# A change to a kernel

A Trainium2 kernel in raw Bass. Each change is traced through the code before it is run; then its result is given, and at the end why.

## The inputs

From the reference program:

~~~python
kernel_name = 'mk_prb_d1_jaxref_r8_148c53'
~~~

The reference program's inputs, by name, type and shape:

~~~text
L0_attn_x: float32 [8, 256, 256]
L0_attn_w_qkv: float32 [768, 256]
L0_attn_b_qkv: float32 [768]
L0_attn_w_o: float32 [256, 256]
L0_attn_b_o: float32 [256]
L0_ffn_gate_w: float32 [64, 256]
L0_ffn_w_gate_up: float32 [64, 352, 256]
L0_ffn_w_down: float32 [64, 256, 176]
L0_ffn_ws_gate_up: float32 [704, 256]
L0_ffn_ws_down: float32 [256, 352]
~~~

## The kernel

This version passes the check below. Parts that the changes do not touch are left out, as marked.

~~~python
import concourse.bass as bass
from concourse import mybir
def block_kernel(nc, x, gate, wqkv, bqk, bvo, wo, wsgu, wsd, wgu, wd, out):
    f32, f32r, bf16, i32, u32 = (mybir.dt.float32, mybir.dt.float32r, mybir.dt.bfloat16,
                                 mybir.dt.int32, mybir.dt.uint32)
    ALU = mybir.AluOpType
    ACT = mybir.ActivationFunctionType
    AX = mybir.AxisListType
    P = 128
    TOK, D = x.shape
    TILES = TOK // P
    B = 8
    SEQ = TOK // B
    H, HD = 16, 16
    DC = D // P
    E = gate.shape[2]
    K = 6
    F = 176
    FH = F // 2
    FS = 2 * F
    SC = -(-FS // P)
    SH = wsd.shape[0]
# ... lines 23 to 27 left out
    OVT = (TOK * K) // P
    ROW = 272
    C_IDX, C_W, C_TOK = D, D + K, D + 2 * K
# ... lines 31 to 42 left out
    def sb(name, shape, dt, at=None):
        n = 2 if dt == bf16 else 4
        for s in shape[1:]:
            n *= s
        where = place[0] if at is None else at[0]
        t = nc.alloc_sbuf_tensor_at(name, shape, dt, offset=where, align_bytes=32)
        if at is None:
            place[0] += (n + 31) // 32 * 32
            assert place[0] <= nc.sbuf_usable_end, (name, place[0])
        else:
            at[0] += (n + 31) // 32 * 32
            assert at[0] <= at[1], (name, at)
        return t
# ... lines 56 to 60 left out
    def within(r, skip=0):
        return [r[0] + skip, r[0] + r[1]]
    ident = sb("ident", [P, P], f32)
    before = sb("before", [P, P], bf16)
# ... lines 65 to 68 left out
    bv = sb("bv", [33, D], f32)
    bv2 = sb("bv2", [33, D], f32r)
# ... lines 71 to 75 left out
    posi = sb("posi", [P, TILES * K], i32)
# ... lines 77 to 81 left out
    wtmp = sb("wtmp", [P, 2, K], f32)
    ids = sb("ids", [P, 4, 2], i32)
    masksum = sb("masksum", [P, E], bf16)
    ovc = sb("ovc", [P, 2, E], f32)
    base = sb("base", [P, TILES, D], f32)
    r_xe = region(TILES * ROW * 4)
    XE = sb("XE", [P, TILES, ROW], f32, within(r_xe))
    r_xt = region(2 * DC * TOK * 4)
    a = within(r_xt)
    XH = sb("XH", [P, DC, TOK], f32r, a)
    XL = sb("XL", [P, DC, TOK], f32r, a)
# ... lines 93 to 102 stand in the diff
    EX = [sb(f"EX{s}", [P, 4, 2 * SEQ], f32, within(r_ws[s], O_SGU * 4)) for s in range(2)]
    a = within(r_raw)
# ... lines 105 to 112 stand in the diff
    QS, KS = [], []
    for s in range(3):
        QS.append(sb(f"QS{s}", [P, 8, SEQ], f32r, a))
        KS.append(sb(f"KS{s}", [P, 8, SEQ], f32r, a))
    LT = sb("LT", [E, TOK], f32, within(r_qk, 2 * 8 * SEQ * 4))
    a = within(r_qk, 2 * 2 * 8 * SEQ * 4)
    sgS = sb("sgS", [P, 2, FS], f32, a)
    aS = sb("aS", [P, 2, SC * SH], f32, a)
    aSTH = sb("aSTH", [SH, 2, SC * P], f32r, a)
    aSTL = sb("aSTL", [SH, 2, SC * P], f32r, a)
# ... lines 123 to 125 left out
    a = within(r_at)
# ... lines 127 to 130 left out
    a = within(r_at)
    oh = sb("oh", [P, TILES * K, E], bf16, a)
    fill = sb("fill", [P, 2, ROW], f32, a)
    bo = sb("bo", [P, D], f32, a)
    a = within(r_xt)
# ... lines 136 to 139 left out
    a = within(r_xe)
# ... lines 141 to 143 left out
    a = within(r_qk)
# ... lines 145 to 153 left out
    ov_y = sb("ov_y", [P, D], f32, a)
    ov_c = sb("ov_c", [P, 4], f32, a)
    ov_id = sb("ov_id", [P, 2], i32, a)
    ov_cmp = sb("ov_cmp", [P, OVT, E], f32, within(r_xt))
    ov_e = sb("ov_e", [P, OVT], f32, within(r_xe))
    ov_ei = sb("ov_ei", [P, OVT], i32, within(r_xe, OVT * 4 + 32))
    PB = [nc.alloc_psum_tensor(f"bank{i}", [P, 512], f32) for i in range(8)]
    S_B, T_B, OT_B, A_B = (0, 1), (2, 3), (4, 7), (5, 6)
    RT_B = S_B + OT_B
    GT = TILES // 4
# ... lines 164 to 170 stand in the diff
    pchain = sem("pool_chain")
    wsh_ok, wsl_ok, wsl2_ok = sem("static_hi_ok"), sem("qkv_lo_ok"), sem("other_lo_ok")
    lt_full, lt_ok = sem("logitsT_full"), sem("logitsT_ok")
    run_ok, prod_ok, prod_free = sem("ranks_ok"), sem("rank_product_ok"), sem("rank_product_used")
    rank_read, oh_ok, mask_ok, tile_ranks_ok = (sem("rank_base_read"), sem("onehot_ok"), sem("mask_ok"),
                                                sem("tile_ranks_ok"))
    a_full, a_hi, a_free = sem("a_full"), sem("a_hi"), sem("a_free")
    lg_full, lg_ok, dlt_ok, ex_ok = sem("logits_full"), sem("logits_ok"), sem("delta_ok"), sem("exp_ok")
    sum_ok = sem("masksum_ok")
    route_ok, fill_in, fill_free = sem("route_ok"), sem("fill_in"), sem("fill_free")
# ... lines 181 to 184 left out
    q_full, k_full, bv_hi, bv_ok = sem("q_full"), sem("k_full"), sem("bv_high"), sem("bv_split")
    q_in, k_in = [sem(f"q_in{s}") for s in range(3)], [sem(f"k_in{s}") for s in range(3)]
# ... lines 187 to 257 left out
    IDENT_OK, FILL_OK, CONSTS = 1, 2, 3
# ... lines 259 to 264 left out
    def maxima_move(eng, hb):
        eng.wait_ge(m_ok, hb + 1)
        b, half = divmod(hb, 2)
        for par in range(2):
            lo = 64 * par + 3 * HD
            eng.dma_start(raw32(QS[b % 3][lo:lo + 1, 4 * half:4 * half + 4, :]), raw32(mTs[par:HH:2, :]))\
               .then_inc(m_in[b % 3], 16)
    def load_w(sp, c, i, e):
        if e is None:
            sp.wait_ge(gu_split, BODY * i + (c - 3))
            sp.wait_ge(wd_split, BODY * i + (c - 3))
        elif e == 0:
            sp.wait_ge(route_ok, 1)
        o = c % 4 * WN
        if e is None:
# ... lines 280 to 282 left out
        sp.dma_start(raw[:, o:o + GO], sg_.rearrange("a p n -> (a p) n")).then_inc(w_in[c % 4], 16)
        sp.dma_start(raw[0:FH, o + GO:o + WN], sd_.rearrange("a p n -> (a p) n")).then_inc(w_in[c % 4], 16)
    def load_rows(sp, c, i, e):
        if e is None:
            sp.wait_ge(xt_full, BODY * i + (c - 3))
            sp.wait_ge(wcol_ok, BODY * i + (c - 3))
            src = xs_d[bass.ds((BODY * i + c) * SLOTS, SLOTS), :]
        else:
            if e == 0:
                sp.wait_ge(scat_in, 16 * TILES * K)
            src = xs_d[e * SLOTS:(e + 1) * SLOTS, :]
        sp.dma_start(xin[:, c % 4, :, :], src.rearrange("(j p) n -> p j n", p=P)).then_inc(r_in[c % 4], 16)
    block_cm = nc.Block()
    block = block_cm.__enter__()
    @block.sync
# ... lines 298 to 309 stand in the diff
        FILLS = 16
        per = E // FILLS
        xs_v = xs_d[0:REG, :].rearrange("(e j p) c -> p e j c", j=2, p=P)
        def fill_part(i):
            for e in range(per * i, per * i + per):
                sp.dma_start(xs_v[:, e, :, :], fill[:, :, :]).then_inc(fill_in, 16)
        def zero_sums(n):
            for r in range(SUM_FILLS):
                sp.dma_start(sums[n][r * SLOTS:(r + 1) * SLOTS, :].rearrange("(j p) c -> p j c", p=P),
                             fill[:, :, 0:D]).then_inc(fill_in, 16)
        def qk_move(b):
            s = b % 3
            if b == 0:
                sp.wait_ge(const_ok, CONSTS)
            if b == 2:
                sp.wait_ge(a_full, USE[("sY", TILES - 1)] + 1)
                for row in ONES_ROWS:
                    sp.dma_start(raw32(KS[2][row:row + 1, :, :]), raw32(KS[0][row:row + 1, :, :]))\
                      .then_inc(ones_in, 16)
            if b >= 3:
# ... lines 330 to 336 stand in the diff
                        lo = 64 * par + HD * r
                        sp.dma_start(raw32(dst[lo:lo + HD, :, :]),
                                     raw32(stg[part][64 * par:64 * par + 64, :, :]))\
                          .then_inc(landed, 16)
        sp.wait_ge(const_ok, FILL_OK)
        sp.dma_start(out[TOK:TOK + SPARE, :].rearrange("(j p) c -> p j c", p=P), fill[:, :, 0:D])\
          .then_inc(out_w, 16)
        for b in range(2):
            for i in range(6 * b, 6 * b + 6):
                fill_part(i)
            qk_move(b)
        for i in range(12, FILLS):
            fill_part(i)
        for n in range(1, CHAINS):
# ... lines 351 to 357 stand in the diff
            if b == B - 1:
                for e in range(4):
                    load_rows(sp, e, 0, e)
            if b >= 1:
                sp.wait_ge(base_ok, b)
                sp.dma_start(out_v[:, 2 * b - 2:2 * b, :], base[:, 2 * b - 2:2 * b, :]).then_inc(out_w, 16)
            if b + 3 < B:
                qk_move(b + 3)
            elif 2 * b + 3 < 2 * B:
                maxima_move(sp, 2 * b + 3)
# ... lines 368 to 380 left out
        with sp.If(over > 0):
            sp.wait_ge(ov_e_ok, 1)
            with sp.Fori(0, OVT, 1) as j:
                with sp.If(over > j):
                    e = sp.value_load(ov_ei[0:1, bass.ds(j, 1)], min_val=0, max_val=E - 1)
                    sp.wait_ge(ov_w, j + 1)
                    sp.dma_start(raw[:, 0:GO], wgu[bass.ds(e, 1), :, :].rearrange("a p n -> (a p) n"))\
                      .then_inc(ov_in, 16)
                    sp.dma_start(raw[0:FH, GO:WN], wd[bass.ds(e, 1), :, :].rearrange("a p n -> (a p) n"))\
# ... lines 390 to 394 left out
    def _(pool):
# ... lines 396 to 401 left out
        pool.affine_select(out=ident[:, :], in_=ident[:, :], compare_op=ALU.not_equal, fill=1.0,
                           base=0, pattern=[[-1, P]], channel_multiplier=1).then_inc(const_ok, 1)
        link(pool.memset(fill[:, :, :], 0.0))
        pool.iota(fill[:, :, C_TOK:C_TOK + 1].bitcast(i32), pattern=[[P, 2], [0, 1]], base=TOK,
                  channel_multiplier=1).then_inc(const_ok, 1)
# ... lines 407 to 411 left out
                                base=0, pattern=[[1, P]], channel_multiplier=-1))
        link(pool.iota(iota_e[:, :], pattern=[[1, E]], base=0, channel_multiplier=0,
                       allow_small_or_imprecise_dtypes=True))
        link(pool.iota(ecur[:, :], pattern=[[1, 4]], base=-4, channel_multiplier=0,
                       allow_small_or_imprecise_dtypes=True))
        link(pool.memset(XE[:, :, C_TOK + 1:ROW], 0.0))
        link(pool.iota(XE[:, :, C_TOK:C_TOK + 1].bitcast(i32), pattern=[[P, TILES], [0, 1]], base=0,
                       channel_multiplier=1))
        link(pool.memset(aS[:, :, FS:SC * SH], 0.0))
# ... lines 421 to 434 stand in the diff
            pool.wait_ge(oh_ok, g + 1)
            acc = mask_v[:, 0, t, :]
            for k in range(1, K):
                add = pool.tensor_tensor(mask[:, t, :], acc, mask_v[:, k, t, :], ALU.add)
                acc = mask[:, t, :]
                if k < K - 1:
                    link(add)
            add.then_inc(mask_ok, 1)
        pool.wait_ge(rank_read, 1)
        for t in range(1, TILES):
            link(pool.tensor_tensor(run[:, t, :], run[:, t - 1, :], mask[:, t - 1, :], ALU.add))
        pool.sem_inc(tile_ranks_ok, 1)
        for g in range(TILES // 2):
# ... lines 448 to 450 left out
            pool.tensor_tensor(
                prod[:, g % 2, :, :].rearrange("p (t k) e -> p t k e", k=K),
                oh[:, 2 * g * K:2 * (g + 1) * K, :].rearrange("p (t k) e -> p t k e", k=K),
                run[:, 2 * g:2 * g + 2, :].rearrange("p t (a e) -> p t a e", a=1)
                .broadcast_to([P, 2, K, E]), ALU.mult).then_inc(prod_ok, 1)
# ... lines 456 to 462 left out
        pool.sem_inc(fill_free, 1)
        pool.wait_ge(fill_in, 16 * FILL_DMAS)
        def scatter(first, n):
            for i in range(first, first + n):
                pool.indirect_dma_start(xs_d, bass.IndirectOffsetOnAxis(ap=posi[:, i:i + 1], axis=0),
                                        XE[:, i // K, :], None).then_inc(scat_in, 16)
        BEFORE_Q, BEFORE_K = 8, 4
        for b in range(3, B):
            for s, before_it, ready, staged in ((1, BEFORE_Q, q_full, stg_q), (3, BEFORE_K, k_full, stg_k)):
# ... lines 472 to 474 left out
                pool.tensor_tensor(stg[s][:, :, :], full[:, :, :], raw32(stg[s - 1][:, :, :]), ALU.subtract)\
                    .then_inc(staged, 1)
        first = (BEFORE_Q + BEFORE_K) * (B - 3)
        scatter(first, TILES * K - first)
        pool.sem_inc(y_free, 1)
        def add(i, c):
# ... lines 481 to 485 left out
            else:
                pool.wait_ge(added[n], 32 * (BODY // CHAINS) * i + 32 * (c // CHAINS))
                pool.sem_inc(y_free, 1)
# ... lines 489 to 503 left out
        pool.sem_inc(y_free, CHAINS)
        over = pool.value_load(nov_i[0:1, 0:1], min_val=0, max_val=OVT)
        with pool.If(over > 0):
            pool.sem_inc(ov_w, 1)
            with pool.Fori(0, OVT, 1) as j:
                with pool.If(over > j):
                    pool.wait_ge(ov_y_ok, j + 1)
                    pool.sem_inc(pchain, 1)
# ... lines 512 to 514 left out
                pool.sem_inc(ov_w, 1)
# ... lines 516 to 519 left out
    def _(pe):
# ... lines 521 to 524 left out
        def claim(u):
            if USE[u] >= 2:
# ... lines 527 to 529 left out
                elif kind == "v":
# ... lines 531 to 534 left out
        def xt_tiles(i):
            pe.wait_ge(xn_ok, 2 * i + 2)
            bk = claim(("xt", i))
            for c in range(DC):
                for j in range(2):
                    last = pe.transpose(bk[:, (2 * c + j) * P:(2 * c + j + 1) * P],
                                        in_=XE[:, 2 * i + j, c * P:(c + 1) * P], identity=ident[:, :])
            last.then_inc(a_full, 1)
        def project(which, b):
            u = (which, b)
            bk = claim(u)
            col = 0 if which == "q" else D
            for k in range(2):
                for c in range(DC):
                    last = product(bk[:, k * SEQ:(k + 1) * SEQ],
                                   static(WSH, O_QKV, c, 3 * D, col + k * P, P),
                                   static(WSL, O_QKV, c, 3 * D, col + k * P, P),
                                   XH[:, c, b * SEQ:(b + 1) * SEQ], XL[:, c, b * SEQ:(b + 1) * SEQ],
                                   c == 0, c == DC - 1)
            last.then_inc(a_full, 1)
        def values(b):
            bk = claim(("v", b))
            if b == 0:
                pe.wait_ge(bv_ok, 1)
            for j in range(2):
                pe.matmul(bk[:, j * D:(j + 1) * D], lhsT=pick[:, :], rhs=bv2[:, :], start=True, stop=False)
                for c in range(DC):
                    t = slice((2 * b + j) * P, (2 * b + j + 1) * P)
                    last = product(bk[:, j * D:(j + 1) * D], XH[:, c, t], XL[:, c, t],
                                   static(WSH, O_QKV, c, 3 * D, 2 * D, D),
                                   static(WSL, O_QKV, c, 3 * D, 2 * D, D), False, c == DC - 1)
            last.then_inc(a_full, 1)
        def scores(n):
            b, h = divmod(n, H)
            k, lo = h // 2, 64 * (h % 2)
            if h == 0:
                pe.wait_ge(q_in[b % 3], moved(b))
                pe.wait_ge(k_in[b % 3], moved(b))
# ... lines 573 to 622 left out
                last = pe.transpose(bk[0:HH, j * P:(j + 1) * P], in_=mx[:, b % 2, j, h:h + HH],
                                    identity=ident[:, :])
            last.then_inc(a_full, 1)
        def out_t(b):
            pe.wait_ge(norm_ok, 4 * b + 4)
            bk = claim(("onT", b))
            for c in range(DC):
                for j in range(2):
                    last = pe.transpose(bk[:, (2 * c + j) * P:(2 * c + j + 1) * P],
                                        in_=On[:, b % 2, j, c * P:(c + 1) * P], identity=ident[:, :])
# ... lines 633 to 638 stand in the diff
                    last = product(bk[:, j * D:(j + 1) * D], OnTH[:, c, j * P:(j + 1) * P],
                                   OnTL[:, c, j * P:(j + 1) * P], static(WSH, O_WO, c, D, 0, D),
                                   static(WSL, O_WO, c, D, 0, D), c == 0, c == DC - 1)
            last.then_inc(a_full, 1)
        def router(g):
            pe.wait_ge(a_free, 2 * g + 2)
            tt = slice(g * GT * P, (g + 1) * GT * P)
            for c in range(DC):
                last = product(PB[RT_B[g]][0:E, :], static(WSH, O_GATE, c, E, 0, E),
                               static(WSL, O_GATE, c, E, 0, E), XH[:, c, tt], XL[:, c, tt],
                               c == 0, c == DC - 1)
            last.then_inc(lt_full, 1)
        def logits(g):
            pe.wait_ge(lt_ok, g + 1)
            for t in range(GT * g, GT * g + GT):
                last = pe.transpose(PB[T_B[t // 8]][:, (t % 8) * E:(t % 8 + 1) * E],
                                    in_=LT[:, t * P:(t + 1) * P], identity=ident[0:E, 0:E])
            if g % 2:
                last.then_inc(lg_full, 1)
# ... lines 658 to 663 left out
        pe.wait_ge(const_ok, IDENT_OK)
        for i in range(4):
            xt_tiles(i)
        pe.wait_ge(wsl_ok, 1)
        router(0)
        xt_tiles(4)
        xt_tiles(5)
        router(1)
        logits(0)
        xt_tiles(6)
        xt_tiles(7)
# ... lines 675 to 683 stand in the diff
        pe.wait_ge(lg_ok, 2)
        def shared_up(t, half):
            if t >= 2:
                pe.wait_ge(sact_ok, t - 1)
            bk = PB[(T_B, OT_B)[t % 2][half]]
            for c in range(DC):
                tt = slice(t * P, (t + 1) * P)
                last = product(bk[:, 0:FS], XH[:, c, tt], XL[:, c, tt],
                               static(WSH, O_SGU, c, 2 * FS, half * FS, FS),
                               static(WSL, O_SGU, c, 2 * FS, half * FS, FS), c == 0, c == DC - 1)
            last.then_inc(sgu_full, 1)
        def shared_down(t):
            pe.wait_ge(sact_ok, t + 1)
            bk = claim(("sT", t))
            for c in range(SC):
                last = pe.transpose(bk[0:SH, c * P:(c + 1) * P], in_=aS[:, t % 2, c * SH:(c + 1) * SH],
                                    identity=ident[:, :])
            last.then_inc(a_full, 1)
        def shared_out(t):
            pe.wait_ge(sat_ok, t + 1)
            bk = claim(("sY", t))
            for c in range(SC):
                last = product(bk[:, 0:D], aSTH[:, t % 2, c * P:(c + 1) * P],
                               aSTL[:, t % 2, c * P:(c + 1) * P],
                               static(WSH, O_SD, c, D, 0, D)[0:SH], static(WSL, O_SD, c, D, 0, D)[0:SH],
                               c == 0, c == SC - 1)
# ... lines 710 to 712 left out
        for t in range(TILES):
# ... lines 714 to 723 left out
            if t in BESIDE:
# ... lines 725 to 727 left out
                elif kind == "rk":
                    rank_base()
                else:
                    project(kind, b)
# ... lines 732 to 784 left out
        for n in range(SLOT_END):
# ... lines 786 to 796 left out
            elif n == UP0_SLOT:
                up(0, 0, 0)
            elif n == UP0_SLOT + 1:
                pe.wait_ge(exp_ok, HEADS)
                rows_t(0, 1)
            elif n == UP0_SLOT + 2:
                up(0, 0, 1)
            elif n == UP0_SLOT + 3:
                up(0, 1, 0)
            elif n == UP0_SLOT + 5:
                up(0, 1, 1)
            u = extra(n)
            if u:
                kind, b = u
                if kind in "qk":
                    project(kind, b)
                elif kind == "v":
                    values(b)
                elif kind == "mT":
                    neg_max_t(b)
                elif kind == "onT":
# ... lines 818 to 836 left out
        with pe.If(over > 0):
            with pe.Fori(0, OVT, 1) as j:
                with pe.If(over > j):
# ... lines 840 to 845 left out
                    for k in range(DC):
                        last = pe.matmul(PB[1][:, 0:GN], lhsT=ov_xT[:, k, :], rhs=raw[:, k * GN:(k + 1) * GN],
# ... lines 848 to 855 left out
                    for k in range(2):
                        last = pe.matmul(PB[3][:, 0:D], lhsT=ov_aT[:, k, :],
                                         rhs=raw[0:FH, GO + k * D:GO + (k + 1) * D], start=k == 0, stop=k == 1)
# ... lines 859 to 861 left out
    def _(sc):
        def high(u, dst, src):
            sc.wait_ge(a_full, USE[u] + 1)
            return nc.scalar.activation(dst, src, ACT.Copy)
        def square_root(g):
            sc.wait_ge(var_ok, g + 1)
            nc.scalar.activation(rstd[:, 4 * g:4 * g + 4, 1], rstd[:, 4 * g:4 * g + 4, 0], ACT.Sqrt)\
              .then_inc(sqrt_ok, 1)
        def xt_high(i):
            u = ("xt", i)
            high(u, XH[:, :, 2 * i * P:(2 * i + 2) * P],
                 bank_of(u)[:, :].rearrange("p (c n) -> p c n", c=DC)).then_inc(a_hi, 1)
        def logits_t(g):
            sc.wait_ge(lt_full, g + 1)
            nc.scalar.activation(LT[:, g * GT * P:(g + 1) * GT * P], PB[RT_B[g]][0:E, :], ACT.Copy)\
              .then_inc(lt_ok, 1)
# ... lines 878 to 891 stand in the diff
        square_root(2)
# ... lines 893 to 910 stand in the diff
            if b >= 1:
                sc.wait_ge((q_in if which == "q" else k_in)[(b - 1) % 3], moved(b - 1))
            sc.wait_ge(a_full, USE[u] + 1)
            for k in range(2):
                last = nc.scalar.activation(stg[s][:, k, :], bank_of(u)[:, k * SEQ:(k + 1) * SEQ],
                                            ACT.Identity, bias=bq[:, s + k:s + k + 1])
            if b < 3:
                last.then_inc(a_hi, 1)
        def stage_full(which, b):
            u = (which, b)
            s = 0 if which == "q" else 2
            if which == "k":
                sc.wait_ge(stg_q, b + 1)
            elif b >= 4:
                sc.wait_ge(stg_k, b)
            for k in range(2):
                last = nc.scalar.activation(full[:, k, :], bank_of(u)[:, k * SEQ:(k + 1) * SEQ],
                                            ACT.Identity, bias=bq[:, s + k:s + k + 1])
            last.then_inc(q_full if which == "q" else k_full, 1)
        def take_values(b):
            u = ("v", b)
            sc.wait_ge(a_full, USE[u] + 1)
            if b >= 2:
                sc.wait_ge(pv_ok, H // 4 * (b - 1))
# ... lines 935 to 948 stand in the diff
                sc.wait_ge(sact_ok, t - 1)
            nc.scalar.activation(sgS[:, t % 2, :], PB[(T_B, OT_B)[t % 2][0]][:, 0:FS], ACT.Silu)\
              .then_inc(ssilu_ok, 1)
        def shared_actT(t):
            u = ("sT", t)
            if t >= 2:
                sc.wait_ge(a_full, USE[("sY", t - 2)] + 1)
            high(u, aSTH[:, t % 2, :], bank_of(u)[0:SH, 0:SC * P]).then_inc(sat_hi, 1)
        shared_act(0)
        for t in range(TILES):
            if t + 1 < TILES:
                shared_act(t + 1)
# ... lines 961 to 966 stand in the diff
            if n == 0:
                sc.wait_ge(a_full, USE[("sY", TILES - 1)] + 1)
            if n % 4 == 0 and g >= 2:
                sc.wait_ge(pv_ok, g - 1)
            nc.scalar.activation(EX[g % 2][:, n % 4, :], PB[T_B[n % 2]][:, :], ACT.Exp, scale=SCALE)\
              .then_inc(exp_ok, 1)
        def take_out(g):
            sc.wait_ge(pv_ok, g + 1)
            if g >= 2:
                sc.wait_ge(a_full, USE[("nt", g - 2)] + 1)
            if g == 0:
                sc.wait_ge(fill_in, 16 * FILL_DMAS)
                sc.wait_ge(route_ok, 1)
            nc.scalar.activation(OTs[:, g % 2, :], PB[OT_B[0]][:, 0:SEQ], ACT.Copy)\
              .then_inc(ot_ok, 1)
        def wait(s, v):
            if not (isinstance(v, int) and v <= 0):
                sc.wait_ge(s, v)
        def gate_high(i, c):
# ... lines 986 to 988 left out
            nc.scalar.activation(GH[c % 2][:, :], raw[:, o:o + GO], ACT.Copy).then_inc(guH_ok, 1)
# ... lines 990 to 993 left out
        def act_high(i, c):
            wait(at_full, BODY * i + c + 1)
            wait(dn_full, BODY * i + c - 1)
            nc.scalar.activation(aTH[c % 2][:, :, :],
                                 PB[A_B[1]][0:FH, :].rearrange("p (k n) -> p k n", k=2), ACT.Copy)\
              .then_inc(atH_ok, 1)
        def rows_high(i, c):
            wait(xt_full, BODY * i + c + 1)
            wait(gu_full, 2 * BODY * i + 2 * (c - 2) + 2)
            nc.scalar.activation(xTH[c % 2][:, :, :],
                                 x_bank(i, c)[:, :].rearrange("p (k n) -> p k n", k=DC), ACT.Copy)\
              .then_inc(xtH_ok, 1)
        def down_high(i, c):
# ... lines 1007 to 1009 left out
            nc.scalar.activation(DH[c % 2][:, :], raw[0:FH, o + GO:o + WN], ACT.Copy).then_inc(dh_ok, 1)
        def weighted(i, c):
            for j in range(2):
# ... lines 1013 to 1016 left out
                nc.scalar.activation(y[:, c % 4, j, :], PB[OT_B[c % 2]][:, j * D:(j + 1) * D],
                                     ACT.Copy, scale=wcol[:, c % 4, j:j + 1]).then_inc(y_ok, 1)
# ... lines 1019 to 1030 left out
        for n in range(SLOT_END):
# ... lines 1032 to 1035 left out
            if n == G0_SLOT:
                sc.wait_ge(a_full, USE[("v", B - 1)] + 1)
                gate_high(0, 0)
            elif n == G0_SLOT + 4:
                gate_high(0, 1)
            elif n == X0_SLOT + 1:
                rows_high(0, 0)
            elif n == UP0_SLOT + 1:
                silu(0, 0, 0)
            elif n == UP0_SLOT + 2:
                rows_high(0, 1)
            elif n == UP0_SLOT + 3:
                silu(0, 0, 1)
            elif n == UP0_SLOT + 4:
                silu(0, 1, 0)
            elif n == UP0_SLOT + 6:
# ... lines 1052 to 1057 left out
            for u in slot_uses(n - 1):
                if u[0] in "qk":
                    stage(*u)
                elif u[0] == "v":
                    take_values(u[1])
                elif u[0] == "onT":
                    if u[1] == 0:
                        sc.wait_ge(fill_free, 1)
                    else:
                        sc.wait_ge(a_full, USE[("o", u[1] - 1)] + 1)
# ... lines 1068 to 1076 left out
        with sc.Fori(1, E // BODY - 1, 1) as i:
# ... lines 1078 to 1083 left out
        over = sc.value_load(nov_i[0:1, 0:1], min_val=0, max_val=OVT)
        with sc.If(over > 0):
            with sc.Fori(0, OVT, 1) as j:
                with sc.If(over > j):
                    sc.wait_ge(ov_gu, j + 1)
                    nc.scalar.activation(ov_a[:, 0, :], PB[1][:, 0:F], ACT.Silu).then_inc(ov_silu, 1)
            sc.wait_ge(ov_w, OVT + 1)
    @block.vector
    def _(ve):
# ... lines 1093 to 1097 left out
        def low(dst, src, hi):
            return nc.vector.tensor_tensor(dst, src, raw32(hi), ALU.subtract)
# ... lines 1100 to 1109 left out
        def normalise(g):
            ve.wait_ge(sqrt_ok, g + 1)
            link(nc.vector.reciprocal(rstd[:, 4 * g:4 * g + 4, 2], rstd[:, 4 * g:4 * g + 4, 1]))
            for t in range(4 * g, 4 * g + 4):
                nc.vector.tensor_scalar(XE[:, t, 0:D], base[:, t, :], mv[:, t, 0:1], rstd[:, t, 2:3],
                                        ALU.subtract, ALU.mult).then_inc(xn_ok, 1)
        def low_of_a(u, dst, src, hi, hi_sem, hi_val):
            ve.wait_ge(hi_sem, hi_val)
            return low(dst, src, hi).then_inc(a_free, 1)
# ... lines 1119 to 1125 left out
        def stage_low(which, b):
# ... lines 1127 to 1130 left out
            for k in range(2):
                last = nc.vector.scalar_tensor_tensor(out=stg[s + 1][:, k, :],
                                                      in0=bank_of(u)[:, k * SEQ:(k + 1) * SEQ],
                                                      scalar=bq[:, s + k:s + k + 1],
                                                      in1=raw32(stg[s][:, k, :]), op0=ALU.add,
                                                      op1=ALU.subtract)
            last.then_inc(stg_q if which == "q" else stg_k, 1)
            ve.wait_ge(stg_q if which == "q" else stg_k, b + 1)
            ve.sem_inc(a_free, 1)
        def values(b):
# ... lines 1141 to 1147 stand in the diff
                                  bank_of(u)[:, :].rearrange("p (t h d) -> p t h d", t=2, h=H)).then_inc(v_ok, 1)
            ve.wait_ge(v_ok, b + 1)
            ve.sem_inc(a_free, 1)
        stats(0)
# ... lines 1152 to 1158 stand in the diff
        xt_low(1)
        normalise(2)
        stats(3)
        xt_low(2)
        xt_low(3)
        normalise(3)
        xt_low(4)
# ... lines 1166 to 1174 stand in the diff
            for t in range(8 * g, 8 * g + 8):
                last = nc.vector.max(top8[:, t, :], L[:, t, :])
            link(last)
# ... lines 1178 to 1188 stand in the diff
                iota_e[:, :].rearrange("p (a b e) -> p a b e", a=1, b=1).broadcast_to([P, 4, K, E]),
                XE[:, 4 * g:4 * g + 4, C_IDX:C_IDX + K].rearrange("p t (k a) -> p t k a", a=1)
                .broadcast_to([P, 4, K, E]), ALU.is_equal))
        def mask_sum():
            ve.wait_ge(mask_ok, 2)
            with nc.allow_low_precision("counts up to 16 are exact"):
                nc.vector.tensor_reduce(masksum[:, :], mask[:, :, :].rearrange("p t e -> p e t"), AX.X,
                                        ALU.add).then_inc(sum_ok, 1)
        def softmax():
            ve.wait_ge(ex_ok, 1)
            link(nc.vector.tensor_reduce(top8[:, :, 0], run[:, :, :], AX.X, ALU.add))
            link(nc.vector.reciprocal(top8[:, :, 1], top8[:, :, 0]))
            link(nc.vector.tensor_tensor(w6, w6, top8[:, :, 1:2].broadcast_to([P, TILES, K]), ALU.mult))
            link(nc.vector.tensor_reduce(top8[:, :, 2], w6, AX.X, ALU.add))
            link(nc.vector.tensor_scalar_add(top8[:, :, 3], top8[:, :, 2], TOPK_EPS))
            link(nc.vector.reciprocal(top8[:, :, 4], top8[:, :, 3]))
            link(nc.vector.tensor_tensor(w6, w6, top8[:, :, 4:5].broadcast_to([P, TILES, K]), ALU.mult))
        tiles_i = L[:, 0, :].bitcast(i32)
        def ranks():
            u = ("rk", 0)
            ve.wait_ge(a_full, USE[u] + 1)
            nc.vector.tensor_copy(run[:, 0, :], bank_of(u)[:, 0:E])
            link(nc.vector.tensor_scalar(tiles_i, bank_of(u)[:, E:2 * E], float(SLOTS - P + 1), 0.0,
                                         ALU.subtract, ALU.max))
            ve.sem_inc(rank_read, 1)
            ve.sem_inc(a_free, 1)
        OVC = (E - 1).bit_length() % 2
        def overflow():
            link(nc.vector.tensor_scalar(tiles_i, tiles_i, 7, None, ALU.logical_shift_right))
            link(nc.vector.tensor_copy(ovc[:, 0, :], tiles_i))
            link(nc.vector.tensor_copy(L[:, 1, :], ovc[:, 0, :]))
# ... lines 1220 to 1227 left out
            link(nc.vector.tensor_tensor(L[:, 2, :], ovc[:, OVC, :], L[:, 1, :], ALU.subtract))
            link(nc.vector.tensor_scalar(L[:, 3, :], L[:, 2, :], float(P), float(REG - SLOTS), ALU.mult,
                                         ALU.add))
            link(nc.vector.scalar_tensor_tensor(out=L[:, 4, :], in0=iota_e[:, :], scalar=-float(SLOTS),
                                                in1=L[:, 3, :], op0=ALU.mult, op1=ALU.add))
        def correct(g):
            corr = L[:, 5:5 + 8, :]
# ... lines 1235 to 1237 left out
            r = run[:, 8 * g:8 * g + 8, :]
            link(nc.vector.scalar_tensor_tensor(out=corr, in0=r, scalar=float(SLOTS),
                                                in1=L[:, 4:5, :].broadcast_to([P, 8, E]),
                                                op0=ALU.is_ge, op1=ALU.mult))
            nc.vector.tensor_tensor(r, r, corr, ALU.add).then_inc(run_ok, 1)
        def slots(g):
            ve.wait_ge(prod_ok, g + 1)
            nc.vector.tensor_reduce(L[:, 13, 0:2 * K], prod[:, g % 2, :, :], AX.X, ALU.add)\
              .then_inc(prod_free, 1)
            ve.wait_ge(prod_free, g + 1)
            link(nc.vector.scalar_tensor_tensor(
                out=posi[:, 2 * g * K:2 * (g + 1) * K].rearrange("p (t k) -> p t k", k=K),
                in0=XE[:, 2 * g:2 * g + 2, C_IDX:C_IDX + K], scalar=float(SLOTS),
                in1=L[:, 13, 0:2 * K].rearrange("p (t k) -> p t k", k=K), op0=ALU.mult, op1=ALU.add))
            if g == TILES // 2 - 1:
# ... lines 1253 to 1258 stand in the diff
            elif t == 4:
                softmax()
            elif t == 6:
                mask_sum()
            elif t == 7:
                overflow()
            elif t in (8, 9):
                correct(t - 8)
            elif 10 <= t < 14:
# ... lines 1268 to 1282 stand in the diff
            if t >= 2:
                ve.wait_ge(a_full, USE[("sT", t - 2)] + 1)
            nc.vector.tensor_tensor(aS[:, t % 2, 0:FS], sgS[:, t % 2, :], PB[(T_B, OT_B)[t % 2][1]][:, 0:FS],
                                    ALU.mult).then_inc(sact_ok, 1)
        def shared_low(t):
            u = ("sT", t)
            ve.wait_ge(sat_hi, t + 1)
            low(aSTL[:, t % 2, :], bank_of(u)[0:SH, 0:SC * P], aSTH[:, t % 2, :]).then_inc(sat_ok, 1)
            ve.wait_ge(sat_ok, t + 1)
            ve.sem_inc(a_free, 1)
# ... lines 1293 to 1302 left out
                ve.wait_ge(m_ok, 2 * b - 2)
            nc.vector.tensor_reduce(mx[:, b % 2, :, h], s_bank(n)[:, :]
                                    .rearrange("p (j n) -> p j n", j=2), AX.X, ALU.max, negate=True)\
              .then_inc(max_ok, 1)
        def neg_max(hb):
            u = ("mT", hb)
            ve.wait_ge(a_full, USE[u] + 1)
            if hb >= 1:
                maxima_in(ve, hb - 1)
            nc.vector.tensor_copy(mTs[:, :], bank_of(u)[0:HH, 0:SEQ]).then_inc(m_ok, 1)
# ... lines 1313 to 1318 stand in the diff
                maximum(n)
            if t + 1 < TILES:
                shared_mul(t + 1)
            for n in now[1:2]:
                maximum(n)
            shared_low(t)
            if t in BESIDE:
                kind, b = BESIDE[t]
                if kind == "mT":
                    neg_max(b)
                elif kind == "rk":
# ... lines 1330 to 1336 left out
        def norm(g):
# ... lines 1338 to 1343 left out
            nc.vector.tensor_tensor(
                On[:, b % 2, :, (g % 4) * 64:(g % 4 + 1) * 64].rearrange("p j (h d) -> p j h d", h=4),
                src[:, :, :, 0:HD],
                rden[:, g % 2, :, :].rearrange("p j (h a) -> p j h a", a=1).broadcast_to([P, 2, 4, HD]),
                ALU.mult).then_inc(norm_ok, 1)
            ve.wait_ge(norm_ok, g + 1)
            ve.sem_inc(a_free, 1)
# ... lines 1351 to 1353 left out
        def gate_low(i, c):
            wait(guH_ok, BODY * i + c + 1)
            o = (c % 4) * WN
            low(GL[c % 2][:, :], raw[:, o:o + GO], GH[c % 2][:, :]).then_inc(gu_split, 1)
# ... lines 1358 to 1362 left out
        def act_low(i, c):
            wait(atH_ok, BODY * i + c + 1)
            low(aTL[c % 2][:, :, :], PB[A_B[1]][0:FH, :].rearrange("p (k n) -> p k n", k=2),
                aTH[c % 2][:, :, :]).then_inc(at_ok, 1)
        def rows_low(i, c):
            wait(xtH_ok, BODY * i + c + 1)
            low(xTL[c % 2][:, :, :], x_bank(i, c)[:, :].rearrange("p (k n) -> p k n", k=DC),
                xTH[c % 2][:, :, :]).then_inc(xt_ok, 1)
        def down_low(i, c):
            wait(dh_ok, BODY * i + c + 1)
            o = (c % 4) * WN
            low(DL[c % 2][:, :], raw[0:FH, o + GO:o + WN], DH[c % 2][:, :]).then_inc(wd_split, 1)
        def weights_of(i, c):
# ... lines 1376 to 1381 left out
            nc.vector.scalar_tensor_tensor(out=wtmp[:, :, :], in0=xin[:, s, :, C_IDX:C_IDX + K],
                                           scalar=ecur[:, s:s + 1], in1=xin[:, s, :, C_W:C_W + K],
# ... lines 1384 to 1398 left out
        for n in range(SLOT_END):
# ... lines 1400 to 1403 left out
            elif n == G0_SLOT + 5:
                gate_low(0, 1)
            elif n == X0_SLOT + 1:
                rows_low(0, 0)
                weights_of(0, 0)
            elif n == UP0_SLOT + 1:
                mul(0, 0, 0)
            elif n == UP0_SLOT + 3:
                mul(0, 0, 1)
            elif n == UP0_SLOT + 4:
                mul(0, 1, 0)
            elif n == UP0_SLOT + 6:
                mul(0, 1, 1)
            for u in [u for u in slot_uses(n - 2) if u[0] == "onT"] + [u for u in slot_uses(n - 1) if u[0] != "onT"]:
# ... lines 1418 to 1420 left out
                elif kind == "mT":
                    neg_max(b)
                elif kind == "onT":
                    hi_n[0] += 1
                    ve.wait_ge(a_hi, hi_n[0])
                    low(OnTL[:, :, :], bank_of(u)[:, :].rearrange("p (c n) -> p c n", c=DC), OnTH[:, :, :])\
                        .then_inc(ont_ok, 1)
                    ve.wait_ge(ont_ok, b + 1)
                    ve.sem_inc(a_free, 1)
                elif kind == "o":
# ... lines 1431 to 1435 left out
                    ve.sem_inc(a_free, 1)
# ... lines 1437 to 1455 left out
        with ve.If(over > 0):
# ... lines 1457 to 1465 left out
            with ve.Fori(0, OVT, 1) as j:
                with ve.If(over > j):
# ... lines 1468 to 1472 left out
                    nc.vector.scalar_tensor_tensor(out=wtmp[:, 0, :], in0=ov_x[:, C_IDX:C_IDX + K],
                                                   scalar=ov_c[:, 0:1], in1=ov_x[:, C_W:C_W + K],
# ... lines 1475 to 1490 left out
def kernel(**inputs):
# ... lines 1492 to 1498 left out
    D = x.shape[1]
# ... lines 1500 to 1504 left out
    E, F = gu.shape[0], dn.shape[2]
# ... lines 1506 to 1508 left out
    arrays = {
        "x": np.ascontiguousarray(x),
        "gate": rows(a["ffn_gate_w"].T),
        "wqkv": rows(a["attn_w_qkv"].T[:, order]),
        "bqk": np.ascontiguousarray(b[order[:2 * D]].reshape(4, 128).T),
        "bvo": np.stack([b[2 * D:], a["attn_b_o"]]),
        "wo": rows(a["attn_w_o"].T),
        "wsgu": rows(a["ffn_ws_gate_up"].T),
        "wsd": rows(ws, len(ws) // chunks),
# ... lines 1518 to 1527 left out
~~~

## The check

Each version is built for the chip and then run in the instruction-level simulator with its race detector on. The run must end, and the outputs must be finite and agree with the reference within bounds. A version can fail by a data race, a semaphore race, a deadlock, NaN or inf, wrong values, a read of memory that it has not written, or a refusal by the build. The simulator fills memory that was never written with NaN and refuses most reads of bytes that still belong to an earlier tile.

## Change 1, to the kernel above

~~~diff
--- before.py
+++ after.py
@@ -93,10 +93,10 @@
     r_raw = region(4 * WN * 4)
     raw = sb("raw", [P, 4 * WN], f32, within(r_raw))
     O_GATE, O_QKV = 0, DC * E
-    O_WO = O_QKV + DC * 3 * D
-    O_SGU = O_WO + DC * D
+    O_SGU = O_QKV + DC * 3 * D
     O_SD = O_SGU + DC * 2 * FS
-    NST = O_SD + SC * D
+    O_WO = O_SD + SC * D
+    NST = O_WO + DC * D
     r_ws = [region(NST * 4) for _ in range(2)]
     WSH = sb("WSH", [P, NST], f32r, within(r_ws[0]))
     WSL = sb("WSL", [P, NST], f32r, within(r_ws[1]))
@@ -105,8 +105,9 @@
     L = sb("L", [P, TILES, E], f32, a)
     mask = sb("mask", [P, TILES, E], bf16, a)
     run = sb("run", [P, TILES, E], f32, a)
+    prod = sb("prod", [P, 2, 2 * K, E], f32, a)
+    a = within(r_raw, NST * 4)
     idx8 = sb("idx8", [P, TILES, 8], u32, a)
-    prod = sb("prod", [P, 2, 2 * K, E], f32, a)
     top8 = sb("top8", [P, TILES, 8], f32, a)
     r_qk = region(3 * 2 * 8 * SEQ * 4)
     a = within(r_qk)
@@ -164,7 +165,8 @@
     def sem(name):
         return nc.alloc_semaphore(name)
     x_in = [sem(f"x_in{g}") for g in range(4)]
-    wq_in, w_in0, b_in = sem("wqkv_in"), sem("weights_in"), sem("bias_in")
+    wq_in, w_in0, wo_in, b_in = sem("wqkv_in"), sem("weights_in"), sem("wo_in"), sem("bias_in")
+    wo_hi, wo_lo, top_ok, v_set = sem("wo_high"), sem("wo_low"), sem("largest_ok"), sem("values_padded")
     const_ok = sem("const_ok")
     var_ok, sqrt_ok, xn_ok = sem("var_ok"), sem("sqrt_ok"), sem("xn_ok")
     chain = sem("vector_chain")
@@ -298,12 +300,12 @@
     def _(sp):
         sp.dma_start(base[:, 0:4, :], x_v[:, 0:4, :]).then_inc(x_in[0], 16)
         sp.dma_start(raw[:, O_GATE:O_QKV].rearrange("p (c n) -> p c n", c=DC), gate).then_inc(wq_in, 16)
-        sp.dma_start(raw[:, O_QKV:O_WO].rearrange("p (c n) -> p c n", c=DC), wqkv).then_inc(wq_in, 16)
+        sp.dma_start(raw[:, O_QKV:O_SGU].rearrange("p (c n) -> p c n", c=DC), wqkv).then_inc(wq_in, 16)
         for g in range(1, 4):
             sp.dma_start(base[:, 4 * g:4 * g + 4, :], x_v[:, 4 * g:4 * g + 4, :]).then_inc(x_in[g], 16)
         sp.dma_start(raw[:, O_SGU:O_SD].rearrange("p (c n) -> p c n", c=DC), wsgu).then_inc(w_in0, 16)
-        sp.dma_start(raw[0:SH, O_SD:NST].rearrange("p (c n) -> p c n", c=SC), wsd).then_inc(w_in0, 16)
-        sp.dma_start(raw[:, O_WO:O_SGU].rearrange("p (c n) -> p c n", c=DC), wo).then_inc(w_in0, 16)
+        sp.dma_start(raw[0:SH, O_SD:O_WO].rearrange("p (c n) -> p c n", c=SC), wsd).then_inc(w_in0, 16)
+        sp.dma_start(raw[:, O_WO:NST].rearrange("p (c n) -> p c n", c=DC), wo).then_inc(wo_in, 16)
         sp.dma_start(bv[:, :], bvo[0:1, :].broadcast_to([33, D])).then_inc(b_in, 16)
         sp.dma_start(bo[:, :], bvo[1:2, :].broadcast_to([P, D])).then_inc(b_in, 16)
         sp.dma_start(bq[:, :], bqk).then_inc(b_in, 16)
@@ -330,7 +332,7 @@
                 sp.wait_ge(st_full, H * (b - 2))
             for dst, parts, ready, landed in ((QS[s], (0, 1, 0), stg_q, q_in[s]), (KS[s], (2, 2, 3), stg_k, k_in[s])):
                 sp.wait_ge(ready, b + 1)
-                if landed is k_in[s] and b >= 3:
+                if landed is k_in[s] and b >= 2:
                     maxima_move(sp, 2 * b - 3)
                 for par in range(2):
                     for r, part in enumerate(parts):
@@ -351,7 +353,6 @@
             zero_sums(n)
         maxima_move(sp, 0)
         qk_move(2)
-        maxima_move(sp, 1)
         for b in range(B + 1):
             if 2 * b + 2 < 2 * B:
                 maxima_move(sp, 2 * b + 2)
@@ -421,14 +422,24 @@
         pool.wait_ge(xn_ok, TILES)
         link(pool.memset(V[:, :, :, :, HD:32], 0.0))
         link(pool.memset(V[:, :, :, :, HD:HD + 1], 1.0))
+        pool.sem_inc(v_set, 1)
         for s in range(2):
             for lo in (32, 96):
                 last = pool.memset(raw32(KS[s][lo:lo + 32, :, :]), 1.0)
         last.then_inc(const_ok, 1)
         pool.wait_ge(const_ok, CONSTS)
         pool.wait_ge(b_in, 48)
-        for t in range(TILES):
+        def add_bo(t):
             pool.tensor_tensor(base[:, t, :], base[:, t, :], bo[:, :], ALU.add).then_inc(xbo_ok, 1)
+        for t in range(8):
+            add_bo(t)
+        pool.wait_ge(top_ok, 1)
+        pool.wait_ge(wsl2_ok, 1)
+        pool.tensor_tensor(run[:, :, :], L[:, :, :], top8[:, :, 0:1].broadcast_to([P, TILES, E]), ALU.subtract)
+        pool.tensor_tensor(XE[:, :, C_W:C_W + K], top8[:, :, 0:K], top8[:, :, 0:1].broadcast_to([P, TILES, K]),
+                           ALU.subtract).then_inc(dlt_ok, 1)
+        for t in range(8, TILES):
+            add_bo(t)
         mask_v = oh[:, :, :].rearrange("p (t k) e -> p k t e", k=K)
         for g in range(2):
             t = slice(8 * g, 8 * g + 8)
@@ -633,6 +644,8 @@
             last.then_inc(a_full, 1)
         def out_proj(b):
             pe.wait_ge(ont_ok, b + 1)
+            if b == 0:
+                pe.wait_ge(wo_lo, 1)
             bk = claim(("o", b))
             for j in range(2):
                 for c in range(DC):
@@ -675,9 +688,9 @@
         router(2)
         logits(1)
         router(3)
-        project("q", 0)
         logits(2)
         logits(3)
+        project("q", 0)
         project("k", 0)
         values(0)
         pe.wait_ge(wsl2_ok, 1)
@@ -878,14 +891,13 @@
         def logits(g):
             sc.wait_ge(lg_full, g + 1)
             if g == 0:
-                sc.wait_ge(wsl2_ok, 1)
                 sc.wait_ge(wsl_ok, 1)
             nc.scalar.activation(L[:, 8 * g:8 * g + 8, :],
                                  PB[T_B[g]][:, :].rearrange("p (t e) -> p t e", t=8), ACT.Copy)\
               .then_inc(lg_ok, 1)
         square_root(0)
         sc.wait_ge(wq_in, 32)
-        nc.scalar.activation(WSH[:, O_GATE:O_WO], raw[:, O_GATE:O_WO], ACT.Copy).then_inc(wsh_ok, 1)
+        nc.scalar.activation(WSH[:, O_GATE:O_SGU], raw[:, O_GATE:O_SGU], ACT.Copy).then_inc(wsh_ok, 1)
         square_root(1)
         xt_high(0)
         xt_high(1)
@@ -893,18 +905,21 @@
         xt_high(2)
         xt_high(3)
         square_root(3)
+        sc.wait_ge(b_in, 48)
+        nc.scalar.activation(bv2[:, :], bv[:, :], ACT.Copy).then_inc(bv_hi, 1)
         logits_t(0)
         xt_high(4)
         xt_high(5)
         logits_t(1)
         xt_high(6)
         xt_high(7)
-        sc.wait_ge(w_in0, 48)
-        nc.scalar.activation(WSH[:, O_WO:O_SD], raw[:, O_WO:O_SD], ACT.Copy)
-        nc.scalar.activation(WSH[0:SH, O_SD:NST], raw[0:SH, O_SD:NST], ACT.Copy).then_inc(wsh_ok, 1)
+        logits(0)
+        sc.wait_ge(w_in0, 32)
+        nc.scalar.activation(WSH[:, O_SGU:O_SD], raw[:, O_SGU:O_SD], ACT.Copy).then_inc(wsh_ok, 1)
         logits_t(2)
         logits_t(3)
-        logits(0)
+        nc.scalar.activation(WSH[0:SH, O_SD:O_WO], raw[0:SH, O_SD:O_WO], ACT.Copy).then_inc(wsh_ok, 1)
+        logits(1)
         def stage(which, b):
             u = (which, b)
             s = 0 if which == "q" else 2
@@ -935,14 +950,15 @@
             nc.scalar.activation(V[:, b % 2, :, :, 0:HD],
                                  bank_of(u)[:, :].rearrange("p (t h d) -> p t h d", t=2, h=H), ACT.Copy)\
               .then_inc(v_ok, 1)
-        sc.wait_ge(b_in, 48)
-        nc.scalar.activation(bv2[:, :], bv[:, :], ACT.Copy).then_inc(bv_hi, 1)
         stage("q", 0)
-        logits(1)
         stage("k", 0)
-        sc.wait_ge(dlt_ok, 1)
-        nc.scalar.activation(run[:, :, :], run[:, :, :], ACT.Exp)
-        nc.scalar.activation(XE[:, :, C_W:C_W + K], XE[:, :, C_W:C_W + K], ACT.Exp).then_inc(ex_ok, 1)
+        def exponents():
+            sc.wait_ge(dlt_ok, 1)
+            nc.scalar.activation(run[:, :, :], run[:, :, :], ACT.Exp)
+            nc.scalar.activation(XE[:, :, C_W:C_W + K], XE[:, :, C_W:C_W + K], ACT.Exp).then_inc(ex_ok, 1)
+        def wo_high():
+            sc.wait_ge(wo_in, 16)
+            nc.scalar.activation(WSH[:, O_WO:NST], raw[:, O_WO:NST], ACT.Copy).then_inc(wo_hi, 1)
         def shared_act(t):
             sc.wait_ge(sgu_full, 2 * t + 1)
             if t >= 2:
@@ -961,6 +977,10 @@
             shared_actT(t)
             if t in BESIDE and BESIDE[t][0] in "qk":
                 stage(*BESIDE[t])
+            if t == 0:
+                wo_high()
+            elif t == 1:
+                exponents()
         def prob(n):
             sc.wait_ge(st_full, n + 1)
             g = n // 4
@@ -1141,7 +1161,7 @@
             u = ("v", b)
             ve.wait_ge(a_full, USE[u] + 1)
             if b == 0:
-                ve.wait_ge(const_ok, CONSTS)
+                ve.wait_ge(v_set, 1)
             if b >= 2:
                 ve.wait_ge(pv_ok, H // 4 * (b - 1))
             nc.vector.tensor_copy(V[:, b % 2, :, :, 0:HD],
@@ -1152,7 +1172,7 @@
         normalise(0)
         stats(1)
         ve.wait_ge(wsh_ok, 1)
-        low(WSL[:, O_GATE:O_WO], raw[:, O_GATE:O_WO], WSH[:, O_GATE:O_WO]).then_inc(wsl_ok, 1)
+        low(WSL[:, O_GATE:O_SGU], raw[:, O_GATE:O_SGU], WSH[:, O_GATE:O_SGU]).then_inc(wsl_ok, 1)
         normalise(1)
         stats(2)
         xt_low(0)
@@ -1166,9 +1186,8 @@
         xt_low(5)
         xt_low(6)
         xt_low(7)
-        ve.wait_ge(wsh_ok, 2)
-        low(WSL[:, O_WO:O_SD], raw[:, O_WO:O_SD], WSH[:, O_WO:O_SD])
-        low(WSL[0:SH, O_SD:NST], raw[0:SH, O_SD:NST], WSH[0:SH, O_SD:NST]).then_inc(wsl2_ok, 1)
+        ve.wait_ge(bv_hi, 1)
+        low(bv2[32:33, :], bv[32:33, :], bv2[32:33, :]).then_inc(bv_ok, 1)
         w6 = XE[:, :, C_W:C_W + K]
         def largest(g):
             ve.wait_ge(lg_ok, g + 1)
@@ -1178,11 +1197,6 @@
             for t in range(8 * g, 8 * g + 8):
                 last = nc.vector.max_index(idx8[:, t, :], top8[:, t, :], L[:, t, :])
             link(last)
-        def differences():
-            nc.vector.tensor_tensor(run[:, :, :], L[:, :, :], top8[:, :, 0:1].broadcast_to([P, TILES, E]),
-                                    ALU.subtract)
-            nc.vector.tensor_tensor(w6, top8[:, :, 0:K], top8[:, :, 0:1].broadcast_to([P, TILES, K]),
-                                    ALU.subtract).then_inc(dlt_ok, 1)
         def one_hot(g):
             link(nc.vector.tensor_tensor(
                 oh[:, 4 * g * K:4 * (g + 1) * K, :].rearrange("p (t k) e -> p t k e", k=K),
@@ -1253,6 +1267,9 @@
                 ve.sem_inc(route_ok, 1)
         def routing(t):
             if t < 4:
+                if t == 1:
+                    ve.wait_ge(wo_hi, 1)
+                    low(WSL[:, O_WO:NST], raw[:, O_WO:NST], WSH[:, O_WO:NST]).then_inc(wo_lo, 1)
                 one_hot(t)
                 if t % 2:
                     ve.sem_inc(oh_ok, 1)
@@ -1268,15 +1285,12 @@
                 slots(2 * (t - 10))
                 slots(2 * (t - 10) + 1)
         largest(0)
+        ve.wait_ge(wsh_ok, 2)
+        low(WSL[:, O_SGU:O_SD], raw[:, O_SGU:O_SD], WSH[:, O_SGU:O_SD])
+        ve.wait_ge(wsh_ok, 3)
+        low(WSL[0:SH, O_SD:O_WO], raw[0:SH, O_SD:O_WO], WSH[0:SH, O_SD:O_WO]).then_inc(wsl2_ok, 1)
         stage_low("q", 0)
-        largest(1)
-        nc.vector.tensor_copy(XE[:, :, C_IDX:C_IDX + K], idx8[:, :, 0:K])
-        differences()
         stage_low("k", 0)
-        ve.wait_ge(bv_hi, 1)
-        ve.wait_ge(const_ok, CONSTS)
-        low(bv2[32:33, :], bv[32:33, :], bv2[32:33, :]).then_inc(bv_ok, 1)
-        values(0)
         def shared_mul(t):
             ve.wait_ge(ssilu_ok, t + 1)
             ve.wait_ge(sgu_full, 2 * t + 2)
@@ -1313,6 +1327,10 @@
             ve.wait_ge(m_ok, hb + 1)
             ve.sem_inc(a_free, 1)
         shared_mul(0)
+        values(0)
+        largest(1)
+        ve.sem_inc(top_ok, 1)
+        nc.vector.tensor_copy(XE[:, :, C_IDX:C_IDX + K], idx8[:, :, 0:K])
         for t in range(TILES):
             now = lead_heads(t)
             for n in now[0:1]:
~~~

### Trace

1. Hunks in order.
- Weight layout: WO moves to the end of `raw`/WSH/WSL. `prod` now follows `run`, and `idx8` and `top8` start at `NST * 4`.
- New semaphores are `wo_in`, `wo_hi`, `wo_lo`, `top_ok` and `v_set`.
- SP: load slices are renamed and WO signals `wo_in`. `maxima_move(sp, 1)` moves inside `qk_move(2)`.
- Pool: adds `v_set`, takes over the two differences, and splits the `bo` adds.
- PE: `out_proj(0)` waits `wo_lo`, and `project("q", 0)` follows the last logits.
- ScalarE: weight splits, `bv2`, logits, the exponents and the WO split are reordered.
- VectorE: `values(0)` waits `v_set`. The `bv2` low part moves early, loses its `const_ok` wait, and `shared_mul(0)` precedes `values(0)`.

2. Layout bytes. With D=256, DC=2, E=64, TILES=16 and FS=352: O_QKV=128, O_SGU=1664, O_SD=3072, O_WO=3840, NST=4352. In `raw` the bytes are SGU 6656–12288, SD 12288–15360 and WO 15360–17408. The overlays are L 0–4096, `mask` to 6144, `run` to 10240, `prod` to 16384, `idx8` 17408–17920 and `top8` to 18432. With F=176, WN=704+512=1216, so `raw` is 19456 bytes and everything fits.

3. Does `prod` hit unread WO? It covers WO's first 1024 bytes. Pool writes `prod` only after `rank_read`, which `ranks()` increments. That function needs the rank product, itself built on the one-hots and masks. VectorE's second `oh_ok` comes at `routing(3)`, after the WO low at t=1, which waited `wo_hi`. Both readers are done.

4. Does `run` hit unread SGU? Pool does `pool.wait_ge(wsl2_ok, 1)` before writing it. VectorE increments that on the SD low, queued after the SGU low on a strict FIFO, and each waited `wsh_ok` 2 or 3, so the ScalarE reads are finished as well. L needs `wsl_ok`, which ScalarE waits for in `logits(0)`. `top8` written by `largest(0)` lies beyond NST, so it touches no weights.

5. EX starts at `O_SGU * 4` = 6656 and takes 4·512·4 = 8192 bytes, ending at 14848, below WO at 15360. The first EX write waits for the last sY, so SGU and SD have been consumed. The late use of WO in `out_proj` survives.

6. Pool differences. `top_ok` follows `largest(1)` and its `link(last)`, and that call waited `lg_ok` 2, so L and `top8` are complete. All operands are SBUF, legal for GpSimd. The second op carries `dlt_ok`; each Q7 core takes the two in order and completion needs all eight cores, so `run` is written too. XE columns 262–267 are disjoint from the index columns 256–261 that VectorE writes meanwhile.

7. Deadlock. VectorE's `shared_mul(0)` needs `sgu_full` 2, from PE after `values(0)`, `wsl2_ok` and `lg_ok` 2. `wsl2_ok` is already signalled by VectorE, and ScalarE reaches `logits(1)` before staging q0, matching PE's new order. `values(0)` needs `v_set`, reached once `xn_ok` is 16. Pool then waits `top_ok`, which follows. SP's `maxima_move(sp, 1)` comes after `stg_k` 3, and k of b=2 is not needed for heads 8–15 of b=0. No cycle appears in the printed lines.

8. Removed waits. VectorE had `ve.wait_ge(const_ok, CONSTS)` before `low(bv2[32:33, :], ...).then_inc(bv_ok, 1)`. The low reads only `bv` and `bv2`, neither written by Pool in the printed code. Who relied on it? PE does `pe.wait_ge(bv_ok, 1)` and then `pe.matmul(..., lhsT=pick[:, :], rhs=bv2[:, :], ...)`. `pick` is a constant, and PE's own printed constant wait is only `pe.wait_ge(const_ok, IDENT_OK)`, value 1.

9. Where is `pick` written? That line is left out. The Pool constant block before `const_ok` 3 is the natural place, with five omitted lines right after the `fill` iota. If so, `bv_ok` carried the order Pool → VectorE → PE before the change. Afterwards `bv_ok` follows `bv_hi`, which follows `b_in`, `sqrt_ok` and `a_full` work, none of it behind a Pool signal past `const_ok` 1. This stays a strong suspicion until a printed write shows the same loss.

10. A printed write shows the same kind of loss: `link(pool.memset(aS[:, :, FS:SC * SH], 0.0))`. SC=3 and FS=352, so SH must be at least 118 and columns 352 up are padding. `shared_down(0)` transposes `aS[:, t % 2, c * SH:(c + 1) * SH]`, whose c=2 slice includes the padding. PE waits `sact_ok` 1. Previously `shared_mul(0)` stood after `values(0)` and its `const_ok` wait, so `sact_ok` 1 implied the memset. Now `shared_mul(0)` comes before `values(0)`, and its chain is `ssilu_ok`, `sgu_full`, the PE and ScalarE.

11. Can `claim(("sT", 0))` close step 10? Its body is left out, but `USE[u] >= 2` suggests waiting for the use two earlier. With xt 0–7, q0, k0, v0 and sT0 in sequence, that is k0, freed before `v_set` is awaited. A lead-head score ahead of `shared_down(0)` would wait `q_in`, behind SP's `const_ok` CONSTS wait, and would close it. Those loop lines are left out. That rescue cannot help `pick`, because PE runs `values(0)` before the loop.

12. Do other Pool constants stay covered? `v_set` follows linked operations, so VectorE has `iota_e` and V's padding before the one-hots and `values(0)`. PE reading V after `v_ok` is also fine. Only PE's reads signalled before VectorE's `v_set` wait lose cover: `pick` through `bv_ok` and the `aS` padding through `sact_ok`.

13. The index copy into XE is unlinked, but `shared_low(0)` waits `sat_ok` behind it on the FIFO, before the omitted place of `routing(0)`.

14. Weighing. Layout, WO split and semaphore counts hold. The likely fault is a Pool constant read by PE with no ordering edge: first `pick` in `values(0)`, then possibly `aS`. The memsets probably finish earlier in time, so values would be right while the race detector still finds no order. An unseen PE wait on `CONSTS` is the main way this could pass. The forecast is a data race.

Verdict before the run: it fails with a data race (chance of passing: 30 in 100).

### Result

The version failed with a data race.

~~~text
RaceCondition: Single-core race (core 0)
READ(pick_57) without proper synchronization with prior op WRITE(pick_57) which is Pool instruction #11, but this READ is only synchronized with Pool instructions through #7.
Prior Instruction I-730 :  PL Memset wait:S[pool_chain]>=3 out=[dt.float32@pick_57_set:[[128, 33], [1, 128]]] mode=Const constant=0  update:S[pool_chain]++1
Current Instruction I-1540 :  PE Matmult wait:S[bv_split]>=1 out=[dt.float32@bank5_set:[[512, 128], [1, 256]]] in=[dt.float32r@bv2_56_set:[[256, 33], [1, 256]], dt.float32r@pick_57_set:[[128, 33], [1, 128]]] start_tensor_calc=True stop_tensor_calc=False tile_size=(64, 128) tile_position=(0, 0) 
~~~

## Trying a fix

Steps 8 to 10 found it: PE's I-1540 reads `pick_57` behind `bv_split` 1, which no longer carries Pool past #7 to memset #11. PE must wait for Pool in `values(0)`; `v_set` there also orders the `aS` padding and keeps VectorE's early split.

~~~diff
--- before.py
+++ after.py
@@ -568,4 +568,5 @@
             if b == 0:
                 pe.wait_ge(bv_ok, 1)
+                pe.wait_ge(v_set, 1)
             for j in range(2):
                 pe.matmul(bk[:, j * D:(j + 1) * D], lhsT=pick[:, :], rhs=bv2[:, :], start=True, stop=False)
~~~

`v_set` follows Pool's linked constant writes, so PE is ordered after `pick` and, in queue order, the `aS` padding before `shared_down(0)`. No cycle appears: Pool signals after `xn_ok` 16 and before `top_ok`, and VectorE has normalised every tile by then. No count or space changes. The remaining risk is a second fault, hidden so far, in the overlays or the moved differences; a pass is likely. Chance of passing: 77 in 100.

The patched version passed the check.

The pass confirms that ordering PE behind Pool cures the race; it does not separately test the `aS` order, nor was the patched version run on a chip. "PE must wait for Pool in `values(0)`" is too strong: VectorE waiting for `v_set` before its `bv2` low part would also serve. PE's `values(0)` now waits for the V memsets too, which is more than `pick` needs; `xt_tiles(7)` had already made PE wait for `xn_ok` 16. The line that writes `pick` and the body of `link` are left out, so the try took their order before `v_set` by inference; the message shows that memset #11 adds to `pool_chain`, and the pass bears the order out.

## Why change 1 failed

A semaphore orders what its incrementer had itself waited for: before the change `ve.wait_ge(const_ok, CONSTS)` ahead of the `bv_ok` increment passed Pool's order on to PE. The Trainium skill's "Trainium Architecture — The Big Picture" says that engines run in parallel, that they synchronise through semaphores alone, and that unsynchronised access is a real hazard. A chip has no such order either, so a stale `pick` is possible.

The trace in hindsight. The trace's forecast was right. Steps 8 and 9 decided it. Step 9 placed the `pick` write in left-out lines by inference; the message confirms a Pool memset. The layout of step 2 recounts to NST=4352 and the EX end of step 5 to 14848.

The `aS` padding of steps 10 and 11 was not reached in the failing run, and its possible rescue lies in left-out lines. The patched version does not depend on that rescue: PE waits `v_set` before `shared_down(0)`, and the linked `aS` memset precedes `v_set`. The pass also settles the layout, deadlock and semaphore doubts for the patched version, in the simulator only.

To carry over. When a wait is removed or moved past a semaphore increment, list every engine that waits on that increment, directly or through another engine, and all the memory that it then reads or writes, not only the operands of the instruction that stood behind the wait. Each such access needs another order if it relied on the wait.
